# A change to a kernel

A Trainium2 kernel in raw Bass. Each change is traced through the code before it is run; then its result is given, and at the end why.

## The inputs

From the reference program:

~~~python
kernel_name = 'mk_conv_attn_hybrid_d2_conv_nchw128_f0c822'
~~~

The reference program's inputs, by name, type and shape:

~~~text
x: float32 [8, 128, 48, 48]
L0_conv_Wq: float32 [128, 128]
L0_conv_bq: float32 [128]
L0_conv_Wk: float32 [128, 128]
L0_conv_bk: float32 [128]
L0_conv_Wv: float32 [128, 128]
L0_conv_bv: float32 [128]
L0_conv_se_w1: float32 [8, 128]
L0_conv_se_w2: float32 [128, 8]
L0_conv_gamma: float32 [1]
L1_ffn_router_w: float32 [128, 8]
L1_ffn_router_b: float32 [8]
L1_ffn_expert_w: float32 [8, 128, 128]
L1_ffn_expert_b: float32 [8, 128]
~~~

## The kernel

This version passes the check below. Parts that the changes do not touch are left out, as marked.

~~~python
import concourse.bass as bass
from concourse import mybir
from contextlib import ExitStack
F32 = mybir.dt.float32
F32R = mybir.dt.float32r
ALU = mybir.AluOpType
ACT = mybir.ActivationFunctionType
AX = mybir.AxisListType
B, C, NTOK = 8, 128, 48 * 48
E, RED = 8, 8
TILE = 128
NT = NTOK // TILE
BW = 3 * TILE
NB = NTOK // BW
TPB = BW // TILE
LW = 2 * BW
LB = NTOK // LW
CHUNK = 512
QC = [(a, min(CHUNK, NTOK - a)) for a in range(0, NTOK, CHUNK)]
GN_EPS, LN_EPS = 1e-5, 1e-5
SHIFT = C / 2.0
LAG = 2
LAG0 = 3
PTS = 6
RING0 = 6
ROW_BUFFER = {(0, 0): 0, (0, 1): 1, (1, 0): 2, (1, 1): 3, (2, 0): 4, (2, 1): 4}
def last_tile(c):
    a, w = QC[c]
    return (a + w) // TILE - 1
def chunk_of(j):
    return j * TILE // CHUNK
def attention0(b, n, j):
    s = []
    k = j % 6
    row = n * TPB + j // 6
    last = len(QC) - 1
    if n < NB and k == last:
        s += [("scores", b, n, row % TPB, last), ("row_max", b, n, row % TPB)]
    if n >= 1:
        s.append(("pt", b, n - 1, j))
    if n >= 1 and j == 9:
        s.append(("baset", b, n - 1))
    if n + 1 < NB and j == 13:
        s.append(("qproj", b, n + 1))
    if n >= 2:
        s += {4: [("ot", b, n - 2)], 15: [("tnt", b, n - 2)]}.get(j, [])
    if n >= 1:
        g = (n - 1) * NT + j - LAG0
        if g >= 0:
            s.append(("pv", b, g // NT, g % NT))
        if g >= 0 and g % NT == NT - 1:
            s.append(("oevac", b, g // NT))
    if n < NB and k < last:
        s.append(("scores", b, n, row % TPB, k))
    if n < NB and k >= last:
        s.append(("exp", b, n, row % TPB, k - last))
    if k < 3 and 1 <= row <= NB * TPB:
        s.append(("exp", b, (row - 1) // TPB, (row - 1) % TPB, k + 2))
    if n >= 2:
        s += {2: [("rowsum", b, n - 2)], 5: [("ln", b, n - 2)], 10: [("lnapply", b, n - 2)],
              15: [("lnhigh", b, n - 2)], 16: [("lnlow", b, n - 2)]}.get(j, [])
    return s
def statistics(b):
    return [("stat", b, m) for m in range(NB)] + [("gn_mean", b), ("gn_dev", b), ("gn_var", b), ("gn_norm", b),
                                                  ("se_in", b), ("se_out", b)]
def normalise(b):
    return [("xgnorm", b, u) for u in range(LB)]
def moe(b, m, norm, experts, out):
    s = {norm: [("uln", b, m)], norm + 1: [("uapply", b, m)], norm + 2: [("ut", b, m)], norm + 3: [("router", b, m)],
         out: [("yt", b, m)]}
    for i, slot in enumerate(experts):
        s.setdefault(slot, []).append(("expert", b, m, i // 2, i % 2))
    return s
MOE_SLOTS = [(2, range(6, 12), 14), (10, range(15, 21), 23),
             (21, range(26, 32), 34), (30, range(35, 41), 43), (39, range(44, 50), 52), (47, [52, 53, 54, 55, 56, 57], 60)]
STATISTICS_SLOTS = [4, 5, 6, 7, 8, 9, 10, 11, 12, 13, 14, 15]
NORMALISE_SLOTS = [14, 15, 16]
PROJECT_SLOTS = {15: [("xg", 0)], 16: [("xg", 1)], 17: [("kproj", 0), ("xg", 2)], 19: [("kproj", 1)], 21: [("kproj", 2)],
                 22: [("kproj", 3)], 23: [("base", 0)], 24: [("kproj", 4)], 25: [("kproj", 5)], 26: [("base", 1)],
                 28: [("vproj", 0)], 29: [("base", 2)], 31: [("vproj", 1)], 32: [("vproj", 2)], 33: [("vproj", 3)],
                 41: [("vproj", 4)], 42: [("vproj", 5)], 43: [("qproj", 0)]}
def merge(slots, more):
    for slot, steps in more.items():
        slots.setdefault(slot, []).extend(steps)
SOON = ("expert", "kproj", "vproj", "qproj")
def first_stage(b):
    s = statistics(b) + normalise(b)
    s += [(step[0], b, step[1]) for slot in sorted(PROJECT_SLOTS) for step in PROJECT_SLOTS[slot]]
    return s + [step for j in range(NT) for step in attention0(b, 0, j)]
def batch(b):
    s = [step for n in range(1, NB + 1) for j in range(NT) for step in attention0(b, n, j)]
    m, end = NB - 1, LB * NT
    beside = {0: [("pv", b, m, NT - 3), ("pv", b, m, NT - 2)],
              1: [("pv", b, m, NT - 1), ("oevac", b, m), ("rowsum", b, m)],
              2: [("ot", b, m)], 3: [("ln", b, m)], 4: [("lnapply", b, m)], 6: [("lnhigh", b, m)],
              7: [("lnlow", b, m)], 8: [("tnt", b, m)]}
    if b + 1 < B:
        merge(beside, {slot: [step] for slot, step in zip(STATISTICS_SLOTS, statistics(b + 1))})
        merge(beside, {slot: [step] for slot, step in zip(NORMALISE_SLOTS, normalise(b + 1))})
        merge(beside, {slot: [(step[0], b + 1, step[1]) for step in steps] for slot, steps in PROJECT_SLOTS.items()})
    blocks = [(b - 1, m) for m in (4, 5)] + [(b, m) for m in range(4)]
    for (c, m), slots in zip(blocks, MOE_SLOTS):
        if c >= 0:
            merge(beside, moe(c, m, *slots))
    for m, slot in enumerate([20, 29, 38, 46, end + 8, end + 11]):
        merge(beside, {slot: [("o1t", b, m)]})
    if b + 1 < B:
        merge(beside, {end + j: attention0(b + 1, 0, j) for j in range(NT)})
    else:
        merge(beside, moe(b, 4, end + 9, range(end + 14, end + 20), end + 21))
        merge(beside, moe(b, 5, end + 17, range(end + 22, end + 28), end + 29))
    for w in range(max(beside) + 1):
        if w < end:
            s.append(("s1", b, w))
        if w == end + LAG - 1:
            s += beside[w]
        if LAG <= w < end + LAG:
            s.append(("pv1", b, w - LAG))
            if (w - LAG) % NT == NT - 1:
                s.append(("o1evac", b, (w - LAG) // NT))
        if w != end + LAG - 1:
            steps = beside.get(w, [])
            first = [step for step in steps if step[0] in SOON and w < end - LAG]
            s += first
            if w < end:
                s.append(("p1low", b, w))
            s += [step for step in steps if step not in first]
    return s
PLAN = first_stage(0) + [step for b in range(B) for step in batch(b)]
RAISES = {
    "stat": [], "gn_mean": ["gn_stats_ready"], "gn_dev": ["ring_full", "gn_dev_ready"],
    "gn_var": ["ring_full", "gn_var_ready", "gn_rstd_ready"], "gn_norm": ["se_in_ready"],
    "se_in": ["ring_full", "se_hidden_ready"], "se_out": ["ring_full", "se_exp_ready"],
    "xgnorm": ["xg_norm_ready"], "xg": ["xg_hi_ready", "xg_lo_ready"], "base": ["base_done"],
    "kproj": ["ring_full", "k_hi_ready", "k_lo_ready"], "vproj": ["ring_full", "v_hi_ready", "v_lo_ready"],
    "baset": ["ring_full", "base_tok_ready"],
    "qproj": ["ring_full", "q_hi_ready", "q_lo_ready"],
# ... lines 138 to 145 left out
    "router": ["ring_full", "logit_max_ready", "gate_exp_ready", "gates_ready"],
    "expert": ["ring_full", "expert_added"], "yt": ["ring_full", "y_chan_ready"],
}
LAST = {"gn_dev": "gn_dev_ready", "gn_var": "gn_var_ready", "se_in": "se_hidden_ready", "se_out": "se_exp_ready",
        "kproj": "k_lo_ready", "vproj": "v_lo_ready", "baset": "base_tok_ready",
        "qproj": "q_lo_ready", "pt": "pt_lo_ready", "ot": "o_added", "tnt": "tnt_lo_ready", "o1t": "o1_added",
        "ut": "u_lo_ready", "router": "logit_max_ready", "expert": "expert_added", "yt": "y_chan_ready"}
CHAINED = {"stat": 1, "gn_dev": 2, "se_out": 6, "rowsum": 3, "ot": 2, "ln": 6, "o1t": 5, "uln": 6, "router": 11,
           "expert": 4, "scores": 1, "lnapply": 2, "uapply": 2}
def linked(step):
    return CHAINED.get(step[0], 0) - (step[0] == "expert" and step[4] == 0)
def count():
    order, links, total = {name: {} for names in RAISES.values() for name in names}, {}, 0
    for step in PLAN:
        for name in RAISES[step[0]]:
            order[name][step] = len(order[name]) + 1
        links[step] = total
        total += linked(step)
    return order, links
ORDER, LINKS = count()
RING = list(ORDER["ring_full"])
def build(nc, x, wq, wk, wv, bq, bk, bv, w1, w2, gamma, rw, rb, ew, eb, y):
    ctx = ExitStack()
    with ctx:
        def sb(name, shape, dt=F32):
            return ctx.enter_context(nc.sbuf_tensor(name, shape, dt))
        ps = ctx.enter_context(nc.psum_tensor("ps", [128, 8, 512], F32))
# ... lines 173 to 179 left out
        w_hi = sb("w_hi", [128, 3, 128], F32R)
        w_lo = sb("w_lo", [128, 3, 128], F32R)
        biases = sb("biases", [128, 5])
        w1_sb = sb("w1_sb", [128, RED])
        w2_sb = sb("w2_sb", [RED, 128])
        rw_pair = sb("rw_pair", [128, 2, E], F32R)
        ew_hi = sb("ew_hi", [128, E * 128], F32R)
        ew_lo = sb("ew_lo", [128, E * 128], F32R)
        x_chan = sb("x_chan", [128, NTOK])
        t_tok = sb("t_tok", [128, NT, 128])
        t_late = sb("t_late", [128, 2 * TPB, 128])
# ... lines 191 to 200 left out
        p_rows = sb("p_rows", [128, 5, NTOK])
# ... lines 202 to 210 left out
        acc_odd = sb("acc_odd", [128, 128])
        y_out = sb("y_out", [128, 2, BW])
        o_chan = y_out[:, 0, :]
        ones = p_rows[:, 4, 0:128]
        p1_f = p_rows[:, 0, 0:2 * LW].rearrange("p (s w) -> p s w", s=2)
        o1_chan = p_rows[:, 3, 0:2 * LW].rearrange("p (s w) -> p s w", s=2)
        xg_f = p_rows[:, 4, :].rearrange("p (s w) -> p s w", s=LB)
        p1_hi = pt_hi[:, :, :].rearrange("p (s a) w -> p s (a w)", a=2)
        p1_lo = pt_lo[:, :, :].rearrange("p (s a) w -> p s (a w)", a=2)
        w_stage = p_rows[:, 0, 0:384].rearrange("p (a w) -> p a w", a=3)
        FOLD = E * 128 + E
        fold_w = p_rows[:, 1, 0:FOLD]
        fold_b = p_rows[:, 2, 0:FOLD]
        fold_d = p_rows[:, 3, 0:FOLD]
        ew_stage, rw_stage = fold_w[:, 0:E * 128], fold_w[:, E * 128:FOLD]
        wait_carrier = sb("wait_carrier", [128, 1])
        gn_raw = sb("gn_raw", [128, NB, 6])
        gn_mv = sb("gn_mv", [128, 2])
        gs = sb("gs", [128, 12])
        gmean, gdev, gsq, gve, grstd, se_in = [gs[:, i:i + 1] for i in range(6)]
# ... lines 231 to 253 left out
        def signal(name):
            return ctx.enter_context(nc.semaphore(name))
        gn_stats_ready = signal("gn_stats_ready")
        ring_full = signal("ring_full")
        gn_dev_ready = signal("gn_dev_ready")
        gn_var_ready = signal("gn_var_ready")
        gn_rstd_ready = signal("gn_rstd_ready")
        se_in_ready = signal("se_in_ready")
        se_hidden_ready = signal("se_hidden_ready")
        se_exp_ready = signal("se_exp_ready")
# ... lines 264 to 268 left out
        k_lo_ready = signal("k_lo_ready")
        base_tok_ready = signal("base_tok_ready")
# ... lines 271 to 303 left out
        gates_ready = signal("gates_ready")
        expert_added = signal("expert_added")
        y_chan_ready = signal("y_chan_ready")
        x_loaded = signal("x_loaded")
        w_loaded = signal("w_loaded")
        consts_made = signal("consts_made")
        column_sums = signal("column_sums")
        bias_left = signal("bias_left")
        bias_folded = signal("bias_folded")
        w_split = signal("w_split")
        vector_chain = signal("vector_chain")
        y_stored = [signal(f"y_stored{i}") for i in range(2)]
        signals = {s.name: s for s in (base_tok_ready, k_lo_ready, expert_added, gn_dev_ready, gn_var_ready,
                                       logit_max_ready, o_added, o1_added, pt_lo_ready, q_lo_ready,
                                       se_exp_ready, se_hidden_ready, tnt_lo_ready, u_lo_ready,
                                       v_lo_ready, y_chan_ready)}
        block = ctx.enter_context(nc.Block())
        N_WLOADS = 13
        W_SPLITS = 7
        FOLD_PARTS = [(0, 512), (512, 1024), (1024, FOLD)]
        def at(sem, *step):
            return ORDER[sem.name][step]
        def ring_index(step):
            return ORDER["ring_full"][step] - 1
        def ring_bank(step):
            return ps[:, RING0 + ring_index(step) % 2, :]
        def filled(step):
            return at(ring_full, *step)
        def chained(step, links):
            return LINKS[step] + links
        def residual(m, k):
            return t_tok[:, TPB * m + k, :] if m < 4 else t_late[:, TPB * (m - 4) + k, :]
        def block_before(b, m):
            return (b, m - 1) if m else (b - 1, NB - 1)
        def tiled(ap):
            return ap.rearrange("p (t w) -> p t w", w=128)
        @block.sync
        def _(sp):
            sp.dma_start(x_chan[:, :], x[0]).then_inc(x_loaded, 16)
            sp.dma_start(w_stage[:, 0, :], wq).then_inc(w_loaded, 16)
            sp.dma_start(w_stage[:, 1, :], wk).then_inc(w_loaded, 16)
            sp.dma_start(w_stage[:, 2, :], wv).then_inc(w_loaded, 16)
            sp.dma_start(biases[:, 0:1], bq).then_inc(w_loaded, 16)
            sp.dma_start(biases[:, 1:2], bk).then_inc(w_loaded, 16)
            sp.dma_start(biases[:, 2:3], bv).then_inc(w_loaded, 16)
            sp.dma_start(biases[:, 3:4], gamma).then_inc(w_loaded, 16)
            sp.dma_start(w1_sb[:, :], w1).then_inc(w_loaded, 16)
            sp.dma_start(w2_sb[:, :], w2).then_inc(w_loaded, 16)
            sp.dma_start(rw_stage, rw).then_inc(w_loaded, 16)
            sp.dma_start(ew_stage, ew).then_inc(w_loaded, 16)
            sp.dma_start(fold_b[:, E * 128:FOLD], rb).then_inc(w_loaded, 16)
            sp.dma_start(fold_b[:, 0:E * 128], eb).then_inc(w_loaded, 16)
            def store(b, mb):
                sp.wait_ge(y_chan_ready, at(y_chan_ready, "yt", b, mb))
                sp.dma_start(y[b, :, mb * BW:(mb + 1) * BW], y_out[:, mb % 2, :]).then_inc(y_stored[mb % 2], 16)
            for b in range(B):
                if b + 1 < B:
                    sp.wait_ge(ring_full, filled(("baset", b, NB - 1)))
                    sp.dma_start(x_chan[:, :], x[b + 1]).then_inc(x_loaded, 16)
                if b:
                    store(b - 1, 4)
                    store(b - 1, 5)
                for mb in range(4):
                    store(b, mb)
            store(B - 1, 4)
            store(B - 1, 5)
            for stored in y_stored:
                sp.wait_ge(stored, 16 * B * (NB // 2))
        @block.gpsimd
        def _(pool):
            pool.memset(ident[:, :], 0.0).then_inc(consts_made, 1)
            pool.memset(group[:, :], 1.0 / 4).then_inc(consts_made, 1)
            pool.memset(lower[:, :, :], 1.0).then_inc(consts_made, 1)
            pool.memset(minus_half[:, :], -0.5).then_inc(consts_made, 1)
            pool.memset(shift[:, :], -SHIFT).then_inc(consts_made, 1)
            pool.memset(plus_one[:, :], 1.0).then_inc(consts_made, 1)
            pool.memset(minus_one[:, :], -1.0).then_inc(consts_made, 1)
            pool.memset(ones[:, :], 1.0).then_inc(consts_made, 1)
            pool.wait_ge(consts_made, 8)
            pool.affine_select(out=ident[:, :], in_=ident[:, :], compare_op=ALU.not_equal, fill=1.0, base=0,
                               pattern=[[-1, 128]], channel_multiplier=1).then_inc(consts_made, 1)
            pool.affine_select(out=group[:, :], in_=group[:, :], compare_op=ALU.is_ge, fill=0.0, base=0,
                               pattern=[[-4, 32], [0, 4]], channel_multiplier=1).then_inc(consts_made, 1)
            pool.affine_select(out=lower[:, :, :], in_=lower[:, :, :], compare_op=ALU.is_gt, fill=0.0, base=0,
                               pattern=[[1, E], [-1, E]], channel_multiplier=0).then_inc(consts_made, 1)
            pool.wait_ge(consts_made, 11)
            pool.affine_select(out=group[:, :], in_=group[:, :], compare_op=ALU.is_ge, fill=0.0, base=3,
                               pattern=[[4, 32], [0, 4]], channel_multiplier=-1).then_inc(consts_made, 1)
            pool.wait_ge(consts_made, 12)
            def take(step):
                kind, b = step[0], step[1]
                if kind == "gn_var":
                    pool.wait_ge(gn_var_ready, at(gn_var_ready, *step))
                    pool.tensor_tensor(grstd, gve, minus_half[:, 0:1], ALU.pow).then_inc(gn_rstd_ready, 1)
                if kind == "ln":
                    pool.wait_ge(ln_var_ready, at(ln_var_ready, *step))
                    pool.tensor_tensor(ln_rs[:, :], ln_ve[:, :], minus_half[:, :], ALU.pow).then_inc(ln_rstd_ready, 1)
                if kind == "uln":
                    pool.wait_ge(u_var_ready, at(u_var_ready, *step))
                    pool.tensor_tensor(u_rs[:, :], u_ve[:, :], minus_half[:, :], ALU.pow).then_inc(u_rstd_ready, 1)
            for step in PLAN:
                take(step)
        @block.scalar
        def _(act):
            act.wait_ge(w_split, W_SPLITS)
            act.wait_ge(consts_made, 12)
            def take(step):
                kind, b = step[0], step[1]
                if kind == "se_out":
                    act.wait_ge(ring_full, filled(step))
                    act.activation(se_e, ring_bank(step)[:, 0:1], ACT.Exp, scale=-1.0).then_inc(se_exp_ready, 1)
                elif kind == "xg":
                    u = step[2]
                    act.wait_ge(xg_norm_ready, at(xg_norm_ready, "xgnorm", b, u))
                    if u == 0 and b:
                        act.wait_ge(ring_full, filled(("qproj", b - 1, NB - 1)))
# ... lines 420 to 427 left out
                elif kind == "kproj":
                    m = step[2]
                    act.wait_ge(ring_full, filled(step))
                    act.activation(k_hi[:, m * BW:(m + 1) * BW], ring_bank(step)[:, 0:BW], ACT.Identity,
                                   bias=biases[:, 1:2]).then_inc(k_hi_ready, 1)
                elif kind == "vproj":
                    m = step[2]
                    act.wait_ge(ring_full, filled(step))
                    if m == 0 and b:
                        act.wait_ge(pv_done, at(pv_done, "pv", b - 1, NB - 1, NT - 1))
                    act.activation(v_hi[:, TPB * m:TPB * (m + 1), :], tiled(ring_bank(step)[:, 0:BW]), ACT.Copy)\
                        .then_inc(v_hi_ready, 1)
                elif kind == "baset":
                    m = step[2]
                    act.wait_ge(ring_full, filled(step))
                    if m == 0 and b:
                        act.wait_ge(expert_added, at(expert_added, "expert", b - 1, 3, TPB - 1, 1))
                        act.wait_ge(o1_added, at(o1_added, "o1t", b - 1, NB - 1))
                    act.activation(t_tok[:, TPB * m:TPB * (m + 1), :], tiled(ring_bank(step)[:, 0:BW]), ACT.Copy)\
                        .then_inc(base_tok_ready, 1)
                elif kind == "qproj":
                    n = step[2]
                    act.wait_ge(ring_full, filled(step))
                    act.activation(q_hi[:, n % 2, :], ring_bank(step)[:, 0:BW], ACT.Identity,
                                   bias=biases[:, 0:1]).then_inc(q_hi_ready, 1)
                elif kind == "exp":
                    n, r, c = step[2:]
# ... lines 455 to 535 left out
                elif kind == "yt":
# ... lines 537 to 540 left out
                    if mb == 4 and b + 1 < B:
                        act.wait_ge(ring_full, filled(("ot", b + 1, NB - 1)))
                    act.activation(y_out[:, mb % 2, :], ring_bank(step)[:, 0:BW], ACT.Identity,
                                   bias=minus_one[:, :])\
                        .then_inc(y_chan_ready, 1)
            for step in PLAN:
                take(step)
        @block.vector
        def _(dve):
            dve.wait_ge(w_loaded, 16 * N_WLOADS)
            dve.wait_ge(consts_made, 12)
            dve.tensor_tensor(biases[:, 4:5], biases[:, 2:3], biases[:, 3:4], ALU.mult).then_inc(w_split, 1)
            dve.tensor_copy(w_hi[:, :, :], w_stage).then_inc(w_split, 1)
            for i, (a, z) in enumerate(FOLD_PARTS):
                dve.wait_ge(column_sums, i + 1)
                dve.tensor_tensor(fold_d[:, a:z], fold_b[:, a:z], ps[:, i, 0:z - a], ALU.subtract)\
                    .then_inc(bias_left, 1)
            dve.wait_ge(bias_left, len(FOLD_PARTS))
            dve.scalar_tensor_tensor(out=fold_w, in0=fold_d, scalar=1.0 / C, in1=fold_w, op0=ALU.mult, op1=ALU.add)\
                .then_inc(bias_folded, 1)
            dve.wait_ge(bias_folded, 1)
            dve.tensor_copy(rw_pair[:, 0, :], rw_stage).then_inc(w_split, 1)
            dve.tensor_copy(ew_hi[:, :], ew_stage).then_inc(w_split, 1)
            dve.wait_ge(w_split, 4)
            dve.tensor_tensor(w_lo[:, :, :], w_stage, w_hi[:, :, :], ALU.subtract).then_inc(w_split, 1)
            dve.tensor_tensor(rw_pair[:, 1, :], rw_stage, rw_pair[:, 0, :], ALU.subtract).then_inc(w_split, 1)
            dve.tensor_tensor(ew_lo[:, :], ew_stage, ew_hi[:, :], ALU.subtract).then_inc(w_split, 1)
            dve.wait_ge(w_split, W_SPLITS)
            def take(step):
                kind, b = step[0], step[1]
                links = [0]
                def link(ins):
                    links[0] += 1
                    ins.then_inc(vector_chain, 1)
                if kind == "stat":
                    m = step[2]
                    if m == 0:
                        dve.wait_ge(x_loaded, 16 * (b + 1))
                    link(dve.bn_stats(gn_raw[:, m, :], x_chan[:, m * BW:(m + 1) * BW]))
                elif kind == "gn_mean":
                    dve.wait_ge(vector_chain, chained(step, 0))
                    dve.memset(wait_carrier[:, :], 0.0)
                    dve.bn_aggr(gn_mv[:, :], gn_raw[:, :, :]).then_inc(gn_stats_ready, 1)
                elif kind == "gn_dev":
                    dve.wait_ge(gn_stats_ready, at(gn_stats_ready, "gn_mean", b))
                    dve.wait_ge(ring_full, filled(step))
                    bank = ring_bank(step)[:, 0:1]
                    link(dve.tensor_copy(gmean, bank))
                    link(dve.tensor_tensor(gdev, gn_mv[:, 0:1], bank, ALU.subtract))
                    dve.wait_ge(vector_chain, chained(step, links[0]))
                    dve.scalar_tensor_tensor(out=gsq, in0=gdev, scalar=gdev, in1=gn_mv[:, 1:2], op0=ALU.mult,
                                             op1=ALU.add).then_inc(gn_dev_ready, 1)
                elif kind == "gn_var":
                    dve.wait_ge(ring_full, filled(step))
                    dve.tensor_scalar(gve, ring_bank(step)[:, 0:1], GN_EPS, None, ALU.add)\
                        .then_inc(gn_var_ready, 1)
                elif kind == "gn_norm":
                    dve.wait_ge(gn_rstd_ready, at(gn_rstd_ready, "gn_var", b))
                    dve.tensor_tensor(se_in, gdev, grstd, ALU.mult).then_inc(se_in_ready, 1)
                elif kind == "se_in":
                    dve.wait_ge(ring_full, filled(step))
                    dve.tensor_scalar(se_h[0:RED, :], ring_bank(step)[0:RED, 0:1], 0.0, None, ALU.max)\
                        .then_inc(se_hidden_ready, 1)
                elif kind == "se_out":
                    dve.wait_ge(se_exp_ready, at(se_exp_ready, *step))
                    link(dve.tensor_scalar(se_tmp, se_e, 1.0, None, ALU.add))
                    dve.wait_ge(vector_chain, chained(step, links[0]))
                    link(dve.reciprocal(ysig, se_tmp))
                    dve.wait_ge(vector_chain, chained(step, links[0]))
# ... lines 610 to 616 left out
                    dve.wait_ge(vector_chain, chained(step, links[0]))
                elif kind == "xgnorm":
                    u = step[2]
                    if u == 0 and b:
                        dve.wait_ge(ring_full, filled(("pt", b - 1, NB - 1, NT - 1)))
                    dve.tensor_scalar(xg_f[:, u, :], x_chan[:, u * LW:(u + 1) * LW], gmean, grstd,
                                      ALU.subtract, ALU.mult).then_inc(xg_norm_ready, 1)
                elif kind == "xg":
                    u = step[2]
                    dve.wait_ge(xg_norm_ready, at(xg_norm_ready, "xgnorm", b, u))
                    dve.wait_ge(xg_hi_ready, at(xg_hi_ready, *step))
                    if u == 0 and b:
                        dve.wait_ge(ring_full, filled(("qproj", b - 1, NB - 1)))
                    dve.tensor_tensor(xg_lo[:, u * LW:(u + 1) * LW], xg_f[:, u, :],
                                      xg_hi[:, u * LW:(u + 1) * LW], ALU.subtract).then_inc(xg_lo_ready, 1)
# ... lines 632 to 791 left out
                elif kind == "expert":
# ... lines 793 to 819 left out
                    if half == 1:
                        dve.wait_ge(vector_chain, chained(step, links[0]))
                        dve.tensor_tensor(even, even, odd, ALU.add).then_inc(expert_added, 1)
                assert links[0] == linked(step), (kind, links[0])
            for step in PLAN:
                take(step)
        @block.tensor
        def _(pe):
            pe.wait_ge(consts_made, 12)
            pe.wait_ge(w_loaded, 16 * N_WLOADS)
            for i, (a, z) in enumerate(FOLD_PARTS):
                pe.matmul(ps[:, i, 0:z - a], ones[:, :], fold_w[:, a:z], start=True, stop=True).then_inc(column_sums, 1)
            pe.wait_ge(w_split, W_SPLITS)
            def three(out, lhs_hi, lhs_lo, rhs_hi, rhs_lo, start=True, stop=True):
                pe.matmul(out, lhs_hi, rhs_hi, start=start, stop=False)
                pe.matmul(out, lhs_hi, rhs_lo, start=False, stop=False)
                return pe.matmul(out, lhs_lo, rhs_hi, start=False, stop=stop)
            def wait_ring(step):
                i = ring_index(step)
                if i >= 2:
                    pe.wait_ge(signals[LAST[RING[i - 2][0]]], at(signals[LAST[RING[i - 2][0]]], *RING[i - 2]))
            def transpose3(step, src):
                wait_ring(step)
                for k in range(TPB):
                    ins = pe.transpose(ring_bank(step)[:, k * 128:(k + 1) * 128], src(k), ident[:, :])
                ins.then_inc(ring_full, 1)
            def project(out, m, w):
                cols = slice(m * BW, (m + 1) * BW)
                return three(out, w_hi[:, w, :], w_lo[:, w, :], xg_hi[:, cols], xg_lo[:, cols])
            def take(step):
# ... lines 850 to 855 left out
                elif kind == "gn_var":
                    wait_ring(step)
                    pe.wait_ge(gn_dev_ready, at(gn_dev_ready, "gn_dev", b))
                    pe.matmul(ring_bank(step)[:, 0:1], group[:, :], gsq, start=True, stop=True)\
                        .then_inc(ring_full, 1)
                elif kind == "se_in":
                    wait_ring(step)
                    pe.wait_ge(se_in_ready, at(se_in_ready, "gn_norm", b))
                    pe.matmul(ring_bank(step)[0:RED, 0:1], w1_sb[:, :], se_in, start=True, stop=True)\
                        .then_inc(ring_full, 1)
                elif kind == "se_out":
                    wait_ring(step)
                    pe.wait_ge(se_hidden_ready, at(se_hidden_ready, "se_in", b))
                    pe.matmul(ring_bank(step)[:, 0:1], w2_sb[:, :], se_h[0:RED, :], start=True, stop=True)\
                        .then_inc(ring_full, 1)
                elif kind == "qproj":
                    m = step[2]
                    pe.wait_ge(xg_lo_ready, at(xg_lo_ready, "xg", b, m // 2))
                    wait_ring(step)
                    project(ring_bank(step)[:, 0:BW], m, 0).then_inc(ring_full, 1)
                elif kind == "kproj":
                    m = step[2]
                    pe.wait_ge(xg_lo_ready, at(xg_lo_ready, "xg", b, m // 2))
                    wait_ring(step)
                    project(ring_bank(step)[:, 0:BW], m, 1).then_inc(ring_full, 1)
                elif kind == "vproj":
                    m = step[2]
                    pe.wait_ge(xg_lo_ready, at(xg_lo_ready, "xg", b, m // 2))
                    wait_ring(step)
                    for k in range(TPB):
# ... lines 886 to 972 left out
                    transpose3(step, lambda k: u_tok[:, k, :])
                elif kind == "router":
                    m = step[2]
                    pe.wait_ge(u_lo_ready, at(u_lo_ready, "ut", b, m))
                    wait_ring(step)
                    for k in range(TPB):
                        tile = slice(k * 128, (k + 1) * 128)
# ... lines 980 to 983 left out
                elif kind == "expert":
# ... lines 985 to 988 left out
                    out = ring_bank(step)
                    three(out, u_hi[:, tile], u_lo[:, tile], ew_hi[:, cols], ew_lo[:, cols]).then_inc(ring_full, 1)
                elif kind == "yt":
                    m = step[2]
                    pe.wait_ge(expert_added, at(expert_added, "expert", b, m, TPB - 1, 1))
                    transpose3(step, lambda k: acc[:, k, :])
            for step in PLAN:
                take(step)
_INS = ["x", "wq", "wk", "wv", "bq", "bk", "bv", "w1", "w2", "gamma", "rw", "rb", "ew", "eb"]
def kernel(x, L0_conv_Wq, L0_conv_bq, L0_conv_Wk, L0_conv_bk, L0_conv_Wv, L0_conv_bv, L0_conv_se_w1, L0_conv_se_w2,
           L0_conv_gamma, L1_ffn_router_w, L1_ffn_router_b, L1_ffn_expert_w, L1_ffn_expert_b):
    import numpy as np
    import concourse.bacc as bacc
    from concourse.bass_utils import run_bass_kernel_spmd
    laid = {
        "x": np.asarray(x).reshape(B, C, NTOK),
        "wq": np.asarray(L0_conv_Wq).T, "wk": np.asarray(L0_conv_Wk).T, "wv": np.asarray(L0_conv_Wv).T,
        "bq": np.asarray(L0_conv_bq).reshape(C, 1), "bk": np.asarray(L0_conv_bk).reshape(C, 1),
        "bv": np.asarray(L0_conv_bv).reshape(C, 1),
        "w1": np.asarray(L0_conv_se_w1).T, "w2": np.asarray(L0_conv_se_w2).T,
        "gamma": np.broadcast_to(np.asarray(L0_conv_gamma).reshape(1, 1), (C, 1)),
        "rw": np.asarray(L1_ffn_router_w),
        "rb": np.broadcast_to(np.asarray(L1_ffn_router_b).reshape(1, E), (C, E)),
        "ew": np.asarray(L1_ffn_expert_w).transpose(1, 0, 2).reshape(C, E * C),
        "eb": np.broadcast_to(np.asarray(L1_ffn_expert_b).reshape(1, E * C), (C, E * C)),
    }
    nc = bacc.Bacc("TRN2", target_bir_lowering=False, num_devices=1)
    arrays, args = {}, []
    for name in _INS:
        arrays[name] = np.ascontiguousarray(laid[name])
        args.append(nc.dram_tensor(name, arrays[name].shape, F32, kind="ExternalInput").ap())
    out = nc.dram_tensor("y", (B, C, NTOK), F32, kind="ExternalOutput").ap()
    build(nc, *args, out)
    r = run_bass_kernel_spmd(nc, [arrays], core_ids=[0])
    return r.results[0]["y"].reshape(B, C, 48, 48)
~~~

## The check

Each version is built for the chip and then run in the instruction-level simulator with its race detector on. The run must end, and the outputs must be finite and agree with the reference within bounds. A version can fail by a data race, a semaphore race, a deadlock, NaN or inf, wrong values, a read of memory that it has not written, or a refusal by the build. The simulator fills memory that was never written with NaN and refuses most reads of bytes that still belong to an earlier tile.

## Change 1, to the kernel above

~~~diff
--- before.py
+++ after.py
@@ -73,6 +73,7 @@
     return s
 MOE_SLOTS = [(2, range(6, 12), 14), (10, range(15, 21), 23),
              (21, range(26, 32), 34), (30, range(35, 41), 43), (39, range(44, 50), 52), (47, [52, 53, 54, 55, 56, 57], 60)]
+LAST_MOE_SLOTS = MOE_SLOTS[:4] + [(39, [44, 45, 45, 46, 46, 47], 49), (45, [50, 51, 51, 52, 52, 53], 55)]
 STATISTICS_SLOTS = [4, 5, 6, 7, 8, 9, 10, 11, 12, 13, 14, 15]
 NORMALISE_SLOTS = [14, 15, 16]
 PROJECT_SLOTS = {15: [("xg", 0)], 16: [("xg", 1)], 17: [("kproj", 0), ("xg", 2)], 19: [("kproj", 1)], 21: [("kproj", 2)],
@@ -83,10 +84,15 @@
     for slot, steps in more.items():
         slots.setdefault(slot, []).extend(steps)
 SOON = ("expert", "kproj", "vproj", "qproj")
-def first_stage(b):
-    s = statistics(b) + normalise(b)
-    s += [(step[0], b, step[1]) for slot in sorted(PROJECT_SLOTS) for step in PROJECT_SLOTS[slot]]
-    return s + [step for j in range(NT) for step in attention0(b, 0, j)]
+def first_stage():
+    s = statistics(0)[:9]
+    s += [("xgnorm", 0, 0), ("xg", 0, 0), ("xgnorm", 0, 1), ("kproj", 0, 0), ("xg", 0, 1), ("kproj", 0, 1), ("xgnorm", 0, 2),
+          ("kproj", 0, 2), ("xg", 0, 2), ("qproj", 0, 0), ("kproj", 0, 3), ("kproj", 0, 4), ("kproj", 0, 5)]
+    rest = {1: [("gn_norm", 0)], 2: [("se_in", 0)], 3: [("se_out", 0)], 5: [("fold", 0, 0)], 7: [("fold", 0, 1), ("base", 0, 0)],
+            9: [("fold", 0, 2)], 11: [("foldsplit", 0)], 13: [("base", 0, 1)], 15: [("base", 0, 2)]}
+    merge(rest, {slot: [("vproj", 0, m)] for m, slot in enumerate([0, 2, 4, 8, 12, 16])})
+    merge(rest, {j: attention0(0, 0, j) for j in range(NT)})
+    return s + [step for j in range(NT) for step in rest[j]]
 def batch(b):
     s = [step for n in range(1, NB + 1) for j in range(NT) for step in attention0(b, n, j)]
     m, end = NB - 1, LB * NT
@@ -99,16 +105,16 @@
         merge(beside, {slot: [step] for slot, step in zip(NORMALISE_SLOTS, normalise(b + 1))})
         merge(beside, {slot: [(step[0], b + 1, step[1]) for step in steps] for slot, steps in PROJECT_SLOTS.items()})
     blocks = [(b - 1, m) for m in (4, 5)] + [(b, m) for m in range(4)]
-    for (c, m), slots in zip(blocks, MOE_SLOTS):
+    for (c, m), slots in zip(blocks, MOE_SLOTS if b + 1 < B else LAST_MOE_SLOTS):
         if c >= 0:
             merge(beside, moe(c, m, *slots))
-    for m, slot in enumerate([20, 29, 38, 46, end + 8, end + 11]):
+    for m, slot in enumerate([20, 29, 38] + ([46, end + 8, end + 11] if b + 1 < B else [44, end + 2, end + 3])):
         merge(beside, {slot: [("o1t", b, m)]})
     if b + 1 < B:
         merge(beside, {end + j: attention0(b + 1, 0, j) for j in range(NT)})
     else:
-        merge(beside, moe(b, 4, end + 9, range(end + 14, end + 20), end + 21))
-        merge(beside, moe(b, 5, end + 17, range(end + 22, end + 28), end + 29))
+        merge(beside, moe(b, 4, end + 3, range(end + 8, end + 14), end + 15))
+        merge(beside, moe(b, 5, end + 11, range(end + 16, end + 22), end + 23))
     for w in range(max(beside) + 1):
         if w < end:
             s.append(("s1", b, w))
@@ -126,11 +132,12 @@
                 s.append(("p1low", b, w))
             s += [step for step in steps if step not in first]
     return s
-PLAN = first_stage(0) + [step for b in range(B) for step in batch(b)]
+PLAN = first_stage() + [step for b in range(B) for step in batch(b)]
 RAISES = {
     "stat": [], "gn_mean": ["gn_stats_ready"], "gn_dev": ["ring_full", "gn_dev_ready"],
     "gn_var": ["ring_full", "gn_var_ready", "gn_rstd_ready"], "gn_norm": ["se_in_ready"],
     "se_in": ["ring_full", "se_hidden_ready"], "se_out": ["ring_full", "se_exp_ready"],
+    "fold": ["ring_full", "bias_left"], "foldsplit": ["bias_folded", "e_hi_ready", "e_split"],
     "xgnorm": ["xg_norm_ready"], "xg": ["xg_hi_ready", "xg_lo_ready"], "base": ["base_done"],
     "kproj": ["ring_full", "k_hi_ready", "k_lo_ready"], "vproj": ["ring_full", "v_hi_ready", "v_lo_ready"],
     "baset": ["ring_full", "base_tok_ready"],
@@ -146,7 +153,7 @@
     "router": ["ring_full", "logit_max_ready", "gate_exp_ready", "gates_ready"],
     "expert": ["ring_full", "expert_added"], "yt": ["ring_full", "y_chan_ready"],
 }
-LAST = {"gn_dev": "gn_dev_ready", "gn_var": "gn_var_ready", "se_in": "se_hidden_ready", "se_out": "se_exp_ready",
+LAST = {"fold": "bias_left", "gn_dev": "gn_dev_ready", "gn_var": "gn_var_ready", "se_in": "se_hidden_ready", "se_out": "se_exp_ready",
         "kproj": "k_lo_ready", "vproj": "v_lo_ready", "baset": "base_tok_ready",
         "qproj": "q_lo_ready", "pt": "pt_lo_ready", "ot": "o_added", "tnt": "tnt_lo_ready", "o1t": "o1_added",
         "ut": "u_lo_ready", "router": "logit_max_ready", "expert": "expert_added", "yt": "y_chan_ready"}
@@ -164,7 +171,7 @@
     return order, links
 ORDER, LINKS = count()
 RING = list(ORDER["ring_full"])
-def build(nc, x, wq, wk, wv, bq, bk, bv, w1, w2, gamma, rw, rb, ew, eb, y):
+def build(nc, x, wqkv, channel, se, ew, eb, y):
     ctx = ExitStack()
     with ctx:
         def sb(name, shape, dt=F32):
@@ -180,8 +187,8 @@
         w_hi = sb("w_hi", [128, 3, 128], F32R)
         w_lo = sb("w_lo", [128, 3, 128], F32R)
         biases = sb("biases", [128, 5])
-        w1_sb = sb("w1_sb", [128, RED])
-        w2_sb = sb("w2_sb", [RED, 128])
+        se_sb = sb("se_sb", [128, RED + 128])
+        w1_sb, w2_sb = se_sb[:, 0:RED], se_sb[0:RED, RED:RED + 128]
         rw_pair = sb("rw_pair", [128, 2, E], F32R)
         ew_hi = sb("ew_hi", [128, E * 128], F32R)
         ew_lo = sb("ew_lo", [128, E * 128], F32R)
@@ -211,7 +218,7 @@
         acc_odd = sb("acc_odd", [128, 128])
         y_out = sb("y_out", [128, 2, BW])
         o_chan = y_out[:, 0, :]
-        ones = p_rows[:, 4, 0:128]
+        ones = t_late[:, 0, :]
         p1_f = p_rows[:, 0, 0:2 * LW].rearrange("p (s w) -> p s w", s=2)
         o1_chan = p_rows[:, 3, 0:2 * LW].rearrange("p (s w) -> p s w", s=2)
         xg_f = p_rows[:, 4, :].rearrange("p (s w) -> p s w", s=LB)
@@ -219,9 +226,8 @@
         p1_lo = pt_lo[:, :, :].rearrange("p (s a) w -> p s (a w)", a=2)
         w_stage = p_rows[:, 0, 0:384].rearrange("p (a w) -> p a w", a=3)
         FOLD = E * 128 + E
-        fold_w = p_rows[:, 1, 0:FOLD]
-        fold_b = p_rows[:, 2, 0:FOLD]
-        fold_d = p_rows[:, 3, 0:FOLD]
+        fold_w = t_tok[:, 0:9, :].rearrange("p t w -> p (t w)")[:, 0:FOLD]
+        fold_b = t_tok[:, 9:18, :].rearrange("p t w -> p (t w)")[:, 0:FOLD]
         ew_stage, rw_stage = fold_w[:, 0:E * 128], fold_w[:, E * 128:FOLD]
         wait_carrier = sb("wait_carrier", [128, 1])
         gn_raw = sb("gn_raw", [128, NB, 6])
@@ -304,22 +310,25 @@
         gates_ready = signal("gates_ready")
         expert_added = signal("expert_added")
         y_chan_ready = signal("y_chan_ready")
-        x_loaded = signal("x_loaded")
-        w_loaded = signal("w_loaded")
+        x_loaded = [signal(f"x_loaded{i}") for i in range(LB)]
+        qkv_loaded = signal("qkv_loaded")
+        biases_loaded = signal("biases_loaded")
+        se_loaded = signal("se_loaded")
+        fold_loaded = signal("fold_loaded")
         consts_made = signal("consts_made")
-        column_sums = signal("column_sums")
         bias_left = signal("bias_left")
         bias_folded = signal("bias_folded")
-        w_split = signal("w_split")
+        e_hi_ready = signal("e_hi_ready")
+        e_split = signal("e_split")
+        w_hi_ready = signal("w_hi_ready")
+        w_lo_ready = signal("w_lo_ready")
         vector_chain = signal("vector_chain")
         y_stored = [signal(f"y_stored{i}") for i in range(2)]
-        signals = {s.name: s for s in (base_tok_ready, k_lo_ready, expert_added, gn_dev_ready, gn_var_ready,
+        signals = {s.name: s for s in (base_tok_ready, k_lo_ready, bias_left, expert_added, gn_dev_ready, gn_var_ready,
                                        logit_max_ready, o_added, o1_added, pt_lo_ready, q_lo_ready,
                                        se_exp_ready, se_hidden_ready, tnt_lo_ready, u_lo_ready,
                                        v_lo_ready, y_chan_ready)}
         block = ctx.enter_context(nc.Block())
-        N_WLOADS = 13
-        W_SPLITS = 7
         FOLD_PARTS = [(0, 512), (512, 1024), (1024, FOLD)]
         def at(sem, *step):
             return ORDER[sem.name][step]
@@ -339,27 +348,25 @@
             return ap.rearrange("p (t w) -> p t w", w=128)
         @block.sync
         def _(sp):
-            sp.dma_start(x_chan[:, :], x[0]).then_inc(x_loaded, 16)
-            sp.dma_start(w_stage[:, 0, :], wq).then_inc(w_loaded, 16)
-            sp.dma_start(w_stage[:, 1, :], wk).then_inc(w_loaded, 16)
-            sp.dma_start(w_stage[:, 2, :], wv).then_inc(w_loaded, 16)
-            sp.dma_start(biases[:, 0:1], bq).then_inc(w_loaded, 16)
-            sp.dma_start(biases[:, 1:2], bk).then_inc(w_loaded, 16)
-            sp.dma_start(biases[:, 2:3], bv).then_inc(w_loaded, 16)
-            sp.dma_start(biases[:, 3:4], gamma).then_inc(w_loaded, 16)
-            sp.dma_start(w1_sb[:, :], w1).then_inc(w_loaded, 16)
-            sp.dma_start(w2_sb[:, :], w2).then_inc(w_loaded, 16)
-            sp.dma_start(rw_stage, rw).then_inc(w_loaded, 16)
-            sp.dma_start(ew_stage, ew).then_inc(w_loaded, 16)
-            sp.dma_start(fold_b[:, E * 128:FOLD], rb).then_inc(w_loaded, 16)
-            sp.dma_start(fold_b[:, 0:E * 128], eb).then_inc(w_loaded, 16)
+            def load(b, u):
+                cols = slice(u * LW, (u + 1) * LW)
+                sp.dma_start(x_chan[:, cols], x[b][:, cols]).then_inc(x_loaded[u], 16)
+            load(0, 0)
+            sp.dma_start(w_stage[:, :, :], wqkv).then_inc(qkv_loaded, 16)
+            load(0, 1)
+            load(0, 2)
+            sp.dma_start(biases[:, 0:4], channel).then_inc(biases_loaded, 16)
+            sp.dma_start(se_sb[:, :], se).then_inc(se_loaded, 16)
+            sp.dma_start(fold_b, eb).then_inc(fold_loaded, 16)
+            sp.dma_start(fold_w, ew).then_inc(fold_loaded, 16)
             def store(b, mb):
                 sp.wait_ge(y_chan_ready, at(y_chan_ready, "yt", b, mb))
                 sp.dma_start(y[b, :, mb * BW:(mb + 1) * BW], y_out[:, mb % 2, :]).then_inc(y_stored[mb % 2], 16)
             for b in range(B):
                 if b + 1 < B:
                     sp.wait_ge(ring_full, filled(("baset", b, NB - 1)))
-                    sp.dma_start(x_chan[:, :], x[b + 1]).then_inc(x_loaded, 16)
+                    for u in range(LB):
+                        load(b + 1, u)
                 if b:
                     store(b - 1, 4)
                     store(b - 1, 5)
@@ -405,7 +412,9 @@
                 take(step)
         @block.scalar
         def _(act):
-            act.wait_ge(w_split, W_SPLITS)
+            act.wait_ge(qkv_loaded, 16)
+            act.activation(w_hi[:, :, :], w_stage, ACT.Copy).then_inc(w_hi_ready, 1)
+            act.wait_ge(biases_loaded, 16)
             act.wait_ge(consts_made, 12)
             def take(step):
                 kind, b = step[0], step[1]
@@ -437,9 +446,15 @@
                         act.wait_ge(pv_done, at(pv_done, "pv", b - 1, NB - 1, NT - 1))
                     act.activation(v_hi[:, TPB * m:TPB * (m + 1), :], tiled(ring_bank(step)[:, 0:BW]), ACT.Copy)\
                         .then_inc(v_hi_ready, 1)
+                elif kind == "foldsplit":
+                    act.wait_ge(bias_folded, 1)
+                    act.activation(rw_pair[:, 0, :], rw_stage, ACT.Copy).then_inc(e_hi_ready, 1)
+                    act.activation(ew_hi[:, :], ew_stage, ACT.Copy).then_inc(e_hi_ready, 1)
                 elif kind == "baset":
                     m = step[2]
                     act.wait_ge(ring_full, filled(step))
+                    if m == 0 and not b:
+                        act.wait_ge(e_split, 2)
                     if m == 0 and b:
                         act.wait_ge(expert_added, at(expert_added, "expert", b - 1, 3, TPB - 1, 1))
                         act.wait_ge(o1_added, at(o1_added, "o1t", b - 1, NB - 1))
@@ -547,25 +562,7 @@
                 take(step)
         @block.vector
         def _(dve):
-            dve.wait_ge(w_loaded, 16 * N_WLOADS)
             dve.wait_ge(consts_made, 12)
-            dve.tensor_tensor(biases[:, 4:5], biases[:, 2:3], biases[:, 3:4], ALU.mult).then_inc(w_split, 1)
-            dve.tensor_copy(w_hi[:, :, :], w_stage).then_inc(w_split, 1)
-            for i, (a, z) in enumerate(FOLD_PARTS):
-                dve.wait_ge(column_sums, i + 1)
-                dve.tensor_tensor(fold_d[:, a:z], fold_b[:, a:z], ps[:, i, 0:z - a], ALU.subtract)\
-                    .then_inc(bias_left, 1)
-            dve.wait_ge(bias_left, len(FOLD_PARTS))
-            dve.scalar_tensor_tensor(out=fold_w, in0=fold_d, scalar=1.0 / C, in1=fold_w, op0=ALU.mult, op1=ALU.add)\
-                .then_inc(bias_folded, 1)
-            dve.wait_ge(bias_folded, 1)
-            dve.tensor_copy(rw_pair[:, 0, :], rw_stage).then_inc(w_split, 1)
-            dve.tensor_copy(ew_hi[:, :], ew_stage).then_inc(w_split, 1)
-            dve.wait_ge(w_split, 4)
-            dve.tensor_tensor(w_lo[:, :, :], w_stage, w_hi[:, :, :], ALU.subtract).then_inc(w_split, 1)
-            dve.tensor_tensor(rw_pair[:, 1, :], rw_stage, rw_pair[:, 0, :], ALU.subtract).then_inc(w_split, 1)
-            dve.tensor_tensor(ew_lo[:, :], ew_stage, ew_hi[:, :], ALU.subtract).then_inc(w_split, 1)
-            dve.wait_ge(w_split, W_SPLITS)
             def take(step):
                 kind, b = step[0], step[1]
                 links = [0]
@@ -574,13 +571,30 @@
                     ins.then_inc(vector_chain, 1)
                 if kind == "stat":
                     m = step[2]
-                    if m == 0:
-                        dve.wait_ge(x_loaded, 16 * (b + 1))
+                    if m % 2 == 0:
+                        dve.wait_ge(x_loaded[m // 2], 16 * (b + 1))
                     link(dve.bn_stats(gn_raw[:, m, :], x_chan[:, m * BW:(m + 1) * BW]))
                 elif kind == "gn_mean":
                     dve.wait_ge(vector_chain, chained(step, 0))
                     dve.memset(wait_carrier[:, :], 0.0)
                     dve.bn_aggr(gn_mv[:, :], gn_raw[:, :, :]).then_inc(gn_stats_ready, 1)
+                    if not b:
+                        dve.wait_ge(w_hi_ready, 1)
+                        dve.tensor_tensor(w_lo[:, :, :], w_stage, w_hi[:, :, :], ALU.subtract).then_inc(w_lo_ready, 1)
+                        dve.wait_ge(biases_loaded, 16)
+                        dve.tensor_tensor(biases[:, 4:5], biases[:, 2:3], biases[:, 3:4], ALU.mult).then_inc(w_lo_ready, 1)
+                elif kind == "fold":
+                    a, z = FOLD_PARTS[step[2]]
+                    dve.wait_ge(ring_full, filled(step))
+                    dve.tensor_tensor(fold_b[:, a:z], fold_b[:, a:z], ring_bank(step)[:, 0:z - a], ALU.subtract)\
+                        .then_inc(bias_left, 1)
+                elif kind == "foldsplit":
+                    dve.wait_ge(bias_left, len(FOLD_PARTS))
+                    dve.scalar_tensor_tensor(out=fold_w, in0=fold_b, scalar=1.0 / C, in1=fold_w, op0=ALU.mult,
+                                             op1=ALU.add).then_inc(bias_folded, 1)
+                    dve.wait_ge(e_hi_ready, 2)
+                    dve.tensor_tensor(rw_pair[:, 1, :], rw_stage, rw_pair[:, 0, :], ALU.subtract).then_inc(e_split, 1)
+                    dve.tensor_tensor(ew_lo[:, :], ew_stage, ew_hi[:, :], ALU.subtract).then_inc(e_split, 1)
                 elif kind == "gn_dev":
                     dve.wait_ge(gn_stats_ready, at(gn_stats_ready, "gn_mean", b))
                     dve.wait_ge(ring_full, filled(step))
@@ -603,6 +617,8 @@
                         .then_inc(se_hidden_ready, 1)
                 elif kind == "se_out":
                     dve.wait_ge(se_exp_ready, at(se_exp_ready, *step))
+                    if not b:
+                        dve.wait_ge(w_lo_ready, 2)
                     link(dve.tensor_scalar(se_tmp, se_e, 1.0, None, ALU.add))
                     dve.wait_ge(vector_chain, chained(step, links[0]))
                     link(dve.reciprocal(ysig, se_tmp))
@@ -617,6 +633,8 @@
                     dve.wait_ge(vector_chain, chained(step, links[0]))
                 elif kind == "xgnorm":
                     u = step[2]
+                    if u == 0:
+                        dve.wait_ge(gn_rstd_ready, at(gn_rstd_ready, "gn_var", b))
                     if u == 0 and b:
                         dve.wait_ge(ring_full, filled(("pt", b - 1, NB - 1, NT - 1)))
                     dve.tensor_scalar(xg_f[:, u, :], x_chan[:, u * LW:(u + 1) * LW], gmean, grstd,
@@ -826,10 +844,6 @@
         @block.tensor
         def _(pe):
             pe.wait_ge(consts_made, 12)
-            pe.wait_ge(w_loaded, 16 * N_WLOADS)
-            for i, (a, z) in enumerate(FOLD_PARTS):
-                pe.matmul(ps[:, i, 0:z - a], ones[:, :], fold_w[:, a:z], start=True, stop=True).then_inc(column_sums, 1)
-            pe.wait_ge(w_split, W_SPLITS)
             def three(out, lhs_hi, lhs_lo, rhs_hi, rhs_lo, start=True, stop=True):
                 pe.matmul(out, lhs_hi, rhs_hi, start=start, stop=False)
                 pe.matmul(out, lhs_hi, rhs_lo, start=False, stop=False)
@@ -858,8 +872,16 @@
                     pe.wait_ge(gn_dev_ready, at(gn_dev_ready, "gn_dev", b))
                     pe.matmul(ring_bank(step)[:, 0:1], group[:, :], gsq, start=True, stop=True)\
                         .then_inc(ring_full, 1)
+                elif kind == "fold":
+                    a, z = FOLD_PARTS[step[2]]
+                    pe.wait_ge(fold_loaded, 32)
+                    wait_ring(step)
+                    pe.matmul(ring_bank(step)[:, 0:z - a], ones[:, :], fold_w[:, a:z], start=True, stop=True)\
+                        .then_inc(ring_full, 1)
                 elif kind == "se_in":
                     wait_ring(step)
+                    if not b:
+                        pe.wait_ge(se_loaded, 16)
                     pe.wait_ge(se_in_ready, at(se_in_ready, "gn_norm", b))
                     pe.matmul(ring_bank(step)[0:RED, 0:1], w1_sb[:, :], se_in, start=True, stop=True)\
                         .then_inc(ring_full, 1)
@@ -876,6 +898,8 @@
                 elif kind == "kproj":
                     m = step[2]
                     pe.wait_ge(xg_lo_ready, at(xg_lo_ready, "xg", b, m // 2))
+                    if not b and not m:
+                        pe.wait_ge(w_lo_ready, 1)
                     wait_ring(step)
                     project(ring_bank(step)[:, 0:BW], m, 1).then_inc(ring_full, 1)
                 elif kind == "vproj":
@@ -973,6 +997,8 @@
                     transpose3(step, lambda k: u_tok[:, k, :])
                 elif kind == "router":
                     m = step[2]
+                    if not b and not m:
+                        pe.wait_ge(e_split, 2)
                     pe.wait_ge(u_lo_ready, at(u_lo_ready, "ut", b, m))
                     wait_ring(step)
                     for k in range(TPB):
@@ -994,23 +1020,26 @@
                     transpose3(step, lambda k: acc[:, k, :])
             for step in PLAN:
                 take(step)
-_INS = ["x", "wq", "wk", "wv", "bq", "bk", "bv", "w1", "w2", "gamma", "rw", "rb", "ew", "eb"]
+_INS = ["x", "wqkv", "channel", "se", "ew", "eb"]
 def kernel(x, L0_conv_Wq, L0_conv_bq, L0_conv_Wk, L0_conv_bk, L0_conv_Wv, L0_conv_bv, L0_conv_se_w1, L0_conv_se_w2,
            L0_conv_gamma, L1_ffn_router_w, L1_ffn_router_b, L1_ffn_expert_w, L1_ffn_expert_b):
     import numpy as np
     import concourse.bacc as bacc
     from concourse.bass_utils import run_bass_kernel_spmd
+    def rows(a):
+        return np.broadcast_to(np.asarray(a, dtype=np.float32).reshape(1, -1), (C, np.asarray(a).size))
+    se = np.zeros((C, RED + C), np.float32)
+    se[:, 0:RED] = np.asarray(L0_conv_se_w1).T
+    se[0:RED, RED:] = np.asarray(L0_conv_se_w2).T
     laid = {
         "x": np.asarray(x).reshape(B, C, NTOK),
-        "wq": np.asarray(L0_conv_Wq).T, "wk": np.asarray(L0_conv_Wk).T, "wv": np.asarray(L0_conv_Wv).T,
-        "bq": np.asarray(L0_conv_bq).reshape(C, 1), "bk": np.asarray(L0_conv_bk).reshape(C, 1),
-        "bv": np.asarray(L0_conv_bv).reshape(C, 1),
-        "w1": np.asarray(L0_conv_se_w1).T, "w2": np.asarray(L0_conv_se_w2).T,
-        "gamma": np.broadcast_to(np.asarray(L0_conv_gamma).reshape(1, 1), (C, 1)),
-        "rw": np.asarray(L1_ffn_router_w),
-        "rb": np.broadcast_to(np.asarray(L1_ffn_router_b).reshape(1, E), (C, E)),
-        "ew": np.asarray(L1_ffn_expert_w).transpose(1, 0, 2).reshape(C, E * C),
-        "eb": np.broadcast_to(np.asarray(L1_ffn_expert_b).reshape(1, E * C), (C, E * C)),
+        "wqkv": np.stack([np.asarray(w).T for w in (L0_conv_Wq, L0_conv_Wk, L0_conv_Wv)], axis=1),
+        "channel": np.stack([np.asarray(L0_conv_bq), np.asarray(L0_conv_bk), np.asarray(L0_conv_bv),
+                             np.broadcast_to(np.asarray(L0_conv_gamma), (C,))], axis=1),
+        "se": se,
+        "ew": np.concatenate([np.asarray(L1_ffn_expert_w).transpose(1, 0, 2).reshape(C, E * C),
+                              np.asarray(L1_ffn_router_w)], axis=1),
+        "eb": np.concatenate([rows(L1_ffn_expert_b), rows(L1_ffn_router_b)], axis=1),
     }
     nc = bacc.Bacc("TRN2", target_bir_lowering=False, num_devices=1)
     arrays, args = {}, []
~~~

### Trace

1. Diff in order.
- `LAST_MOE_SLOTS`, the `o1t` slots and the tail `moe` slots: order of the last batch (b=7).
- `first_stage()`: new order for batch 0, with `fold`, `foldsplit` and `vproj` spread over j=0..17.
- `RAISES`/`LAST`: `fold` becomes a ring step released by `bias_left`; `foldsplit` raises `bias_folded`, `e_hi_ready`, `e_split`.
- Buffers: `se_sb` holds both SE weights, `ones` moves to `t_late[:, 0, :]`, `fold_w`/`fold_b` move to `t_tok`.
- Semaphores: `x_loaded` is split in three, and `qkv_loaded`, `biases_loaded`, `se_loaded`, `fold_loaded`, `w_hi_ready`, `w_lo_ready`, with `e_hi_ready`, `e_split` and the existing `ring_full`, replace `w_loaded`, `w_split`, `column_sums`.
- Engine bodies: the weight split moves into ACT's head and `gn_mean`; the fold moves into steps. Host layout is packed to match.

2. Slices and packing. `statistics(0)[:9]` is six `stat`, then `gn_mean`, `gn_dev`, `gn_var`; `gn_norm`, `se_in`, `se_out` return at j=1,2,3. `FOLD` = 1032 fits the 9*128 = 1152 columns of each `t_tok` half. `wqkv` stacked on axis 1 is (128,3,128), as `w_stage`; `channel` gives columns bq, bk, bv, gamma; `ew` and `eb` both put experts first and router last, matching the 1024 split. `se_sb` is 136 floats, the sum of the two tensors it replaces. The gamma broadcast to (C,) needs a scalar or (1,) parameter and `np.stack` needs (C,) biases, the usual shapes.

3. Weights. ACT waits `qkv_loaded` 16 and writes `w_hi`. DVE in `gn_mean` waits `w_hi_ready` 1 and writes `w_lo`, first increment of `w_lo_ready`; the product into `biases[:, 4:5]` is the second. Could PE's wait for 1 be met by the second? Both come from DVE, which the Trainium skill gives as a strict FIFO, so 1 means `w_lo`. The first projection in the plan is `("kproj", 0, 0)`, exactly where `if not b and not m` places the wait; `qproj` and `vproj` come later on PE. `w_hi` is covered through DVE's own wait.

4. Does exp overwrite `w_stage` (`p_rows[:, 0]`) early? Row 0's exp first appears at j=4. It needs scores, which need k, which needs PE past `w_lo_ready` 1; both reads of `w_stage` are finished by then.

5. Group statistics. Each `stat` pair waits `x_loaded[m // 2]` at 16*(b+1), for m=0, 2, 4; only one DMA per semaphore is in flight. Reloads come after the last `baset` of the batch, so a wait for 16 cannot be fed by batch 1. `xgnorm` now runs before `gn_norm`, which formerly held the wait for `grstd`; the new `dve.wait_ge(gn_rstd_ready, ...)` at u==0 supplies it. `gmean` was observed by `gn_dev`'s chain wait; a wait or an explicit drain is needed because the Trainium skill says the automatic DRAIN after every DVE op does not make same-engine read-after-write safe.

6. Projection order: xgnorm0, xg0, xgnorm1, kproj0, xg1, kproj1, xgnorm2, kproj2, xg2, qproj0, kproj3..5. kproj2 and 3 need u=1, kproj4 and 5 need u=2; each `xg` stands earlier in the plan. ACT, DVE and PE take the same plan order, so no cycle arises here. `xg_f` in row 4 is reused by row 2's exp at j=16; its readers finished before kproj 5, on which row scores rest. `ones` no longer shares row 4.

7. Ring. Sequence after kproj5: vproj0, se_in, vproj1, se_out, vproj2, fold0, fold1, vproj3, fold2, vproj4, qproj1, vproj5. vproj3 waits for fold0 through `LAST["fold"]` = `bias_left`, value 1, raised by the DVE subtraction that reads that bank; `bias_left` was added to `signals`. Banks 6 and 7 alternate, and 512 fp32 fill exactly one bank. DVE reads one PSUM operand in that subtraction, which is legal.

8. Fold data. PE waits `fold_loaded` 32, the full sum of both DMAs, so a partial count cannot deceive it. DVE reads `fold_b` only after `filled(step)`, hence after both loads. `foldsplit` waits `bias_left` 3, and by then all three matmul reads of `fold_w` have been observed, so the in-place update is ordered. ACT waits `bias_folded` 1, makes the high parts; DVE waits `e_hi_ready` 2 and subtracts. Can ACT and DVE lock at j=11? ACT's earlier exps need row maxima at j=4 and 10, already issued by DVE; DVE's earlier steps need only ACT steps before j=11. It runs through. `ORDER` counts one for `e_hi_ready` but no `at` uses that name.

9. First consumers. `baset` (0,0) at n=1, j=9 overwrites `t_tok` and waits `e_split` 2, after ACT's reads as well as DVE's. `router` (0,0) waits `e_split` 2 and is the first MoE matmul, since c=-1 is skipped. `ones` in `t_late` is set before `consts_made` 12 and read by the folds; batch 0 writes residual blocks 4 and 5 long after those ring counts.

10. SE and biases. PE waits `se_loaded` at `se_in`, which also precedes `se_out`'s use of `w2_sb`. ACT waits `biases_loaded` at its head. DVE in `se_out` waits `w_lo_ready` 2 before the lines that use the product. `base` 0 stands at j=7, after `se_out` at 3. The body of `base` is left out, and so is its engine; its place after `se_out` and after all `xgnorm` is kept. pv's body is also left out; vproj5 at j=16 still precedes n=1.

11. Last batch, end=54. Block 2: uln 39, ut 41, router 42, experts 44..47, yt 49. Block 3: uln 45, ut 47, router 48, experts 50..53, yt 55. At slot 47 the expert is in `SOON`, so it precedes `ut`; ACT and DVE can refill `u_hi`/`u_lo` only after ut's ring count, later than that expert's matmuls. yt 49 precedes expert 50, so `acc` is transposed before `filled(expert)` lets DVE write again.

12. Does `beside[55]` exist, as `s += beside[w]` at w = end+1 demands? `yt` (7,3) sits at 55, so there is no KeyError. `o1evac` u=2 is appended at w=55 after that; `o1t` 4 at 56 and 5 at 57 follow it. `o1t` 5 now precedes `uln` 4, where the old tail had it after. Would a shared statistics buffer be lost? Batches 0..6 already place both `o1t` at end+8 and end+11 ahead of the next batch's `uln` at slots 2 and 10, so the plan tolerates two pending blocks; the body itself is left out. The tail blocks at 57..69 and 65..77 keep the old spacing.

13. Weighing. Every removed wait has a successor at its first printed consumer, and no cycle showed. The riskiest new access is the staging of fold data in `t_tok`, overwritten by `baset`; `act.wait_ge(e_split, 2)` closes it. The remaining doubt is in hidden bodies such as `base`, `o1t` and `uln`. The forecast is a pass.

Verdict before the run: it passes the check (chance of passing: 84 in 100).

### Result

The version passed the check. It also gave the right result on a Trainium2 chip.

## Why change 1 passed

A near version read memory that it had not written, or went out of bounds:

~~~text
RuntimeError: Attempt to read data for sbuf tensor gs (id: 48) accessed memory that's uninitialized
~~~

From that version to this one:

~~~diff
--- before.py
+++ after.py
@@ -634,4 +634,6 @@
                 elif kind == "xgnorm":
                     u = step[2]
+                    if u == 0:
+                        dve.wait_ge(gn_rstd_ready, at(gn_rstd_ready, "gn_var", b))
                     if u == 0 and b:
                         dve.wait_ge(ring_full, filled(("pt", b - 1, NB - 1, NT - 1)))
~~~

The place that the near version breaks is `grstd`, a column of `gs`. Pool writes it in `gn_var`: `pool.tensor_tensor(grstd, gve, minus_half[:, 0:1], ALU.pow).then_inc(gn_rstd_ready, 1)`. DVE's own `gn_var` only produces `gve`.

In the kernel before the change, `gn_norm` came before every `xgnorm`, and its `dve.wait_ge(gn_rstd_ready, ...)` protected the read. The new `first_stage` cuts `statistics(0)[:9]` after `gn_var`, puts `("xgnorm", 0, 0)` early, and moves `gn_norm` to j=1. The replacement wait under `if u == 0:` is therefore what keeps Pool's write ahead of DVE's read.

The near version lacks just these two lines. Its DVE can reach `tensor_scalar(... gmean, grstd ...)` before Pool has written, and the message reports an uninitialized read of `gs`. It names the tensor, not the column. `grstd` is the likely one, since `gmean` is already covered by `gn_dev`'s chain wait for 2 links.

The rule comes from the code and the architecture page of the Trainium skill: engines run in parallel and synchronize only through semaphores, so plan order does not order Pool before DVE. On a chip the near version could read a stale value (not run).

The trace in hindsight. The forecast was right, and step 5 decided it: it saw that `xgnorm` "now runs before `gn_norm`, which formerly held the wait" and cited the line that replaces it. Step 13 ranked the `t_tok` staging as riskier; the near version shows that the `grstd` wait is also indispensable.

Recounted: nine steps kept from `statistics(0)`, `end` = 54, `yt` at 55, tail blocks 57 to 69 and 65 to 77, and `vproj` 3 two ring places after `fold` 0.

Steps 10, 11 and 12 rested partly on left-out bodies (`base`, `pv`, the `u_hi` and `acc` writers, `o1t`, `uln`), and step 6 on the unseen row-buffer use. The pass settles those doubts for the simulator; the separate chip result was correct too.

To carry over. When a reorder moves a consumer ahead of a step that held its only wait on another engine's result, list every operand of the moved instruction and check that a wait on each producer now stands before it.
